# A change to a kernel

A Trainium2 kernel in raw Bass. Each change is traced through the code before it is run; then its result is given, and at the end why.

## The inputs

From the reference program:

~~~python
kernel_name = 'mk_flamingo_gated_d1_seqx_r4_3ad7b4'
~~~

The reference program's inputs, by name, type and shape:

~~~text
x: float32 [32, 100, 256]
ctx_1024: float32 [32, 361, 256]
mask_BxSxS2_bf1: bool [32, 100, 361]
g_xattn: float32 [1]
g_ffn: float32 [1]
L0_xattn_Wq: float32 [256, 256]
L0_xattn_bq: float32 [256]
L0_xattn_Wk: float32 [256, 256]
L0_xattn_bk: float32 [256]
L0_xattn_Wv: float32 [256, 256]
L0_xattn_bv: float32 [256]
L0_xattn_Wo: float32 [256, 256]
L0_xattn_bo: float32 [256]
L0_ffn_q_w: float32 [1024, 256]
L0_ffn_k_w: float32 [1024, 256]
L0_ffn_v_w: float32 [64, 256, 128]
L0_ffn_o_w: float32 [64, 128, 256]
L0_ffn_sel_v_w: float32 [64, 256]
L0_ffn_sel_o_w: float32 [64, 256]
L0_ffn_route_scale: float32 [1]
~~~

## The kernel

This version passes the check below. Parts that the changes do not touch are left out, as marked.

~~~python
from contextlib import ExitStack
import concourse.bass as bass
from concourse import mybir
F32 = mybir.dt.float32
F16 = mybir.dt.float16
U8 = mybir.dt.uint8
ALU = mybir.AluOpType
ACT = mybir.ActivationFunctionType
AX = mybir.AxisListType.X
NB, SQ, SK, D = 32, 100, 361, 256
T = NB * SQ
P = 128
NT = T // P
DC = D // P
XH, XD = 16, 16
XG = P // XD
KC = 3
KW = -(-SK // KC)
SKP = KC * KW
KL = SK - (KC - 1) * KW
H, E, PD = 8, 8, 128
HE = H * E
WS = 64.0
EPS = 1e-5
BIG = 3.4028234663852886e38
NW = 400
NC = T // NW
V_BANK = (2, 0, 1)
def at_least(eng, sem, value):
    if not isinstance(value, int) or value > 0:
        eng.wait_ge(sem, value)
def pass_wait(eng, passed):
    eng.sem_inc(passed, 1)
class Batch:
    def __init__(self, n, par, half):
        self.n, self.par, self.half = n, par, half
    def next(self):
        return Batch(self.n + 1, 1 - self.par, self.half + self.par)
    def before(self):
        return Batch(self.n - 1, 1 - self.par, self.half - (1 - self.par))
def fixed(n):
    return Batch(n, n % 2, n // 2)
def batches(eng, body):
    body(fixed(0))
    body(fixed(1))
    with eng.Fori(1, NB // 2 - 1) as i:
        body(Batch(2 * i, 0, i))
        body(Batch(2 * i + 1, 1, i))
    body(fixed(NB - 2))
    body(fixed(NB - 1))
def is_first(b):
    return isinstance(b.n, int) and b.n == 0
def is_last(b):
    return isinstance(b.n, int) and b.n == NB - 1
class Store:
    def __init__(self, nc, ctx):
        self.nc, self.ctx = nc, ctx
    def sbuf(self, name, shape, dt=F32):
        return self.ctx.enter_context(self.nc.sbuf_tensor(name, shape, dt))
    def psum(self, name, shape):
        return self.ctx.enter_context(self.nc.psum_tensor(name, shape, F32))
    def sem(self, name):
        return self.ctx.enter_context(self.nc.semaphore(name))
    def sems(self, name, n):
        return [self.sem(f"{name}_{i}") for i in range(n)]
def rstd_steps(dve, mv, std, rstd, half, s_step, s_std, base):
    var = mv[:, :, 1]
    dve.tensor_scalar(var, var, EPS, None, ALU.add).then_inc(s_step, 1)
# ... lines 69 to 85 left out
def stage_queries(nc, k, x, g_xattn, g_ffn, wq_t, bq, q_parts):
    with ExitStack() as ctx:
# ... lines 88 to 95 left out
        std, rstd, half = (m.sbuf(n, [P, NT]) for n in ("q_std", "q_rstd", "q_half"))
# ... lines 97 to 105 left out
        s_xn, s_t, s_xnt, s_q, s_hi, s_lo, s_out = (
            m.sem(f"q_s_{n}") for n in ("xn", "t", "xnt", "q", "hi", "lo", "out"))
        with nc.Block() as block:
            @block.sync
            def _(sp):
                for i in range(5):
                    sp.dma_start(xt[:, 5 * i:5 * i + 5, :],
                                 x[640 * i:640 * i + 640, :].rearrange("(t p) d -> p t d", p=P)
                                 ).then_inc(s_x[i], 16)
                sp.dma_start(wq[:, :, :], wq_t.rearrange("(c p) e -> p c e", p=P)).then_inc(s_w, 16)
                sp.dma_start(bqc[:, :], bq).then_inc(s_w, 16)
                for i, g in enumerate((g_xattn, g_ffn)):
                    sp.dma_start(k.tanh_g[:, i:i + 1], g.partition_broadcast(P)).then_inc(s_g, 16)
                for g in range(2):
                    cut = slice(g * T // 2, (g + 1) * T // 2)
                    sp.wait_ge(s_hi, DC * NC // 2 * (g + 1))
                    sp.dma_start(q_parts[0, :, cut].rearrange("(c p) t -> p c t", p=P),
                                 qhi[:, :, cut]).then_inc(s_out, 16)
                    sp.wait_ge(s_lo, DC * NC // 2 * (g + 1))
                    sp.dma_start(q_parts[1, :, cut].rearrange("(c p) t -> p c t", p=P),
                                 qlo[:, :, cut]).then_inc(s_out, 16)
                sp.wait_ge(s_out, 64)
            @block.gpsimd
            def _(pool):
                pool.memset(k.ident[:, :], 0.0).then_inc(s_id, 1)
                pool.wait_ge(s_id, 1)
                pool.affine_select(out=k.ident[:, :], in_=k.ident[:, :], compare_op=ALU.not_equal,
                                   fill=1.0, base=0, pattern=[[-1, P]],
                                   channel_multiplier=1).then_inc(s_id, 1)
            @block.vector
            def _(dve):
                for t in range(NT):
                    if t % 5 == 0:
                        dve.wait_ge(s_x[t // 5], 16)
                    dve.bn_stats(st[:, t, :], xt[:, t, :]).then_inc(s_st, 1)
                dve.wait_ge(s_st, NT)
                for t in range(NT):
                    dve.bn_aggr(mv[:, t, :], st[:, t, :]).then_inc(s_mv, 1)
                dve.wait_ge(s_mv, NT)
                rstd_steps(dve, mv, std, rstd, half, s_step, s_std, 0)
                def normalize(t, par):
                    at_least(dve, s_t, t - 1)
                    dve.tensor_scalar(xn[:, par, :], xt[:, t, :], mv[:, t, 0:1], rstd[:, t:t + 1],
                                      ALU.subtract, ALU.mult).then_inc(s_xn, 1)
                for t in range(NT):
                    normalize(t, t % 2)
                dve.wait_ge(s_w, 32)
                for n in range(DC * NC):
                    c, w = n % DC, n // DC
                    dve.wait_ge(s_hi, n + 1)
                    dve.scalar_tensor_tensor(
                        out=qlo[:, c, w * NW:(w + 1) * NW], in0=pq[:, n % 4, 0:NW],
                        scalar=bqc[:, c:c + 1], in1=qhi[:, c, w * NW:(w + 1) * NW],
                        op0=ALU.add, op1=ALU.subtract).then_inc(s_lo, 1)
            @block.scalar
            def _(act):
                act.wait_ge(s_g, 32)
                act.activation(k.tanh_g[:, :], k.tanh_g[:, :], ACT.Tanh).then_inc(s_tanh, 1)
                act.wait_ge(s_step, 1)
                act.activation(std[:, :], mv[:, :, 1], ACT.Sqrt).then_inc(s_std, 1)
                for t in range(NT):
                    act.wait_ge(s_t, t + 1)
                    act.activation(xnt[:, :, t * P:(t + 1) * P],
                                   pt[:, t % 2, 0:DC * P].rearrange("p (c n) -> p c n", c=DC),
                                   ACT.Copy).then_inc(s_xnt, 1)
                act.wait_ge(s_w, 32)
                for n in range(DC * NC):
                    c, w = n % DC, n // DC
                    act.wait_ge(s_q, n + 1)
                    act.activation(qhi[:, c, w * NW:(w + 1) * NW], pq[:, n % 4, 0:NW],
                                   ACT.Identity, bias=bqc[:, c:c + 1]).then_inc(s_hi, 1)
            @block.tensor
            def _(pe):
                pe.wait_ge(s_id, 2)
                for t in range(NT):
                    pe.wait_ge(s_xn, t + 1)
                    at_least(pe, s_xnt, t - 1)
                    for c in range(DC):
                        last = pe.transpose(pt[:, t % 2, c * P:(c + 1) * P],
                                            xn[:, t % 2, c * P:(c + 1) * P], k.ident[:, :])
                    last.then_inc(s_t, 1)
                pe.wait_ge(s_w, 32)
                pe.wait_ge(s_xnt, NT)
                for n in range(DC * NC):
                    c, w = n % DC, n // DC
                    at_least(pe, s_lo, n - 3)
                    for kc in range(DC):
                        last = pe.matmul(pq[:, n % 4, 0:NW], wq[:, kc, c * P:(c + 1) * P],
                                         xnt[:, kc, w * NW:(w + 1) * NW],
                                         start=kc == 0, stop=kc == DC - 1)
                    last.then_inc(s_q, 1)
def stage_cross(nc, k, x, ctx_t, mask, wk_t, bk, wv_t, bv, wo_t, bo, q_parts, k_parts, x1):
    with ExitStack() as ctx:
        m = Store(nc, ctx)
        wk, wv, wo = (m.sbuf(f"c_{n}", [P, DC, D]) for n in ("wk", "wv", "wo"))
        bkc, bvc = m.sbuf("c_bk", [P, DC]), m.sbuf("c_bv", [P, DC])
        bor = m.sbuf("c_bo", [1, D])
        ones = m.sbuf("c_ones", [P, P])
        bvb = m.sbuf("c_bvb", [P, DC, P])
        tgbo = m.sbuf("c_tgbo", [P, D])
        ctxb = m.sbuf("c_ctx", [P, 2, DC, SK])
# ... lines 207 to 214 left out
        x1b = m.sbuf("c_x1", [SQ, 2, D])
        sm = m.sbuf("c_sm", [SQ, 4, SK])
        nmax = m.sbuf("c_nmax", [SQ, 4])
        ex = m.sbuf("c_ex", [SQ, 4, SKP])
        ext = m.sbuf("c_ext", [KW, 4, KC * SQ])
# ... lines 220 to 222 left out
        rt = m.sbuf("c_rt", [P, DC * SQ])
        an = m.sbuf("c_an", [P, DC * SQ])
        p_s = m.psum("c_ps", [P, 2, 512])
        p_t = m.psum("c_pt", [P, 2, 512])
        p_a = m.psum("c_pa", [P, 512])
        p_p = m.psum("c_pp", [P, 3, 512])
        s_w, s_one, s_zero, s_bvb, s_bo, s_tg = (m.sem(f"c_s_{n}") for n in ("w", "one", "zero", "bvb", "bo", "tg"))
        s_ctx, s_kw, s_kst, s_qst, s_mask, s_x, s_st = (
            m.sems(f"c_s_{n}", 2) for n in ("ctx", "kw", "kst", "qst", "mask", "x", "st"))
        s_k, s_khi, s_klo, s_v, s_vz, s_mb, s_xb = (
            m.sem(f"c_s_{n}") for n in ("k", "khi", "klo", "v", "vz", "mb", "xb"))
        s_s, s_sm, s_ex, s_t, s_ext, s_pv = (m.sem(f"c_s_{n}") for n in ("s", "sm", "ex", "tr", "ext", "pv"))
        s_pass_dve, s_pass_pool, s_pass_sp = (m.sem(f"c_s_pass_{n}") for n in ("dve", "pool", "sp"))
        s_rd, s_rdx, s_r, s_rt, s_an, s_o, s_x1 = (
            m.sem(f"c_s_{n}") for n in ("rd", "rdx", "r", "rt", "an", "o", "x1"))
        with nc.Block() as block:
            @block.sync
            def _(sp):
                def load_ctx(b):
                    at_least(sp, s_v, KC * (b.n - 1))
                    sp.dma_start(ctxb[:, b.par, :, :],
                                 ctx_t[b.n, :, :].rearrange("(c p) s -> p c s", p=P)
                                 ).then_inc(s_ctx[b.par], 16)
                def load_queries(b):
                    at_least(sp, s_s, XH * (b.n - 1))
                    for ab in range(2):
                        for r in range(4):
                            row = 64 * ab + XD * r
                            src = q_parts[r // 2, :, bass.ds(b.n * SQ, SQ)].rearrange(
                                "(j a d) q -> a d j q", a=2, d=XD)
                            sp.dma_start(qst[row:row + XD, b.par, ab::2, :], src[ab]).then_inc(s_qst[b.par], 16)
                def load_rest(b):
                    at_least(sp, s_mb, b.n - 1)
                    pass_wait(sp, s_pass_sp)
                    sp.dma_start(mraw[:, b.par, :], mask[b.n, :, :]).then_inc(s_mask[b.par], 16)
                    at_least(sp, s_xb, b.n - 1)
                    sp.dma_start(xb[:, b.par, :], x[bass.ds(b.n * SQ, SQ), :]).then_inc(s_x[b.par], 16)
                def stack_keys(b):
                    for part, done, src in ((0, s_khi, khi), (1, s_klo, klo)):
                        sp.wait_ge(done, DC * (b.n + 1))
                        sp.dma_start(k_parts[b.par, part, :, :].rearrange("(c p) s -> p c s", p=P),
                                     src[:, b.par, :, :]).then_inc(s_kw[b.par], 16)
                    sp.wait_ge(s_kw[b.par], 32 * (b.half + 1))
                    at_least(sp, s_s, XH * (b.n - 1))
                    for ab in range(2):
                        for r in range(4):
                            row = 64 * ab + XD * r
                            src = k_parts[b.par, r % 2, :, :].rearrange("(j a d) s -> a d j s", a=2, d=XD)
                            sp.dma_start(kst[row:row + XD, b.par, :, :], src[ab]).then_inc(s_kst[b.par], 16)
                def store(b):
                    sp.wait_ge(s_x1, b.n + 1)
                    sp.dma_start(x1[bass.ds(b.n * SQ, SQ), :], x1b[:, b.par, :]).then_inc(s_st[b.par], 16)
                for dst, src in ((wk, wk_t), (wv, wv_t), (wo, wo_t)):
                    sp.dma_start(dst[:, :, :], src.rearrange("(c p) e -> p c e", p=P)).then_inc(s_w, 16)
                for dst, src in ((bkc, bk), (bvc, bv)):
                    sp.dma_start(dst[:, :], src).then_inc(s_w, 16)
                sp.dma_start(bor[:, :], bo.rearrange("(a n) -> a n", a=1)).then_inc(s_w, 16)
                load_ctx(fixed(0))
                load_ctx(fixed(1))
                load_rest(fixed(0))
                sp.wait_ge(s_zero, 1)
                load_queries(fixed(0))
                stack_keys(fixed(0))
                def body(b):
                    if not is_last(b):
                        n = b.next()
                        load_queries(n)
                        load_rest(n)
                        if not is_last(n):
                            load_ctx(n.next())
                        stack_keys(n)
                    if not is_first(b):
                        store(b.before())
                batches(sp, body)
                store(fixed(NB - 1))
                for par in range(2):
                    sp.wait_ge(s_st[par], 16 * NB // 2)
            @block.gpsimd
            def _(pool):
                pool.memset(qst[:, :, :, :], 0.0).then_inc(s_zero, 1)
                pool.memset(vz[:, :, :, :, :, :], 0.0).then_inc(s_zero, 1)
                pool.memset(ex[:, :, :], 0.0).then_inc(s_zero, 1)
                pool.wait_ge(s_tg, 1)
                def body(b):
                    pool.wait_ge(s_mask[b.par], 16 * (b.half + 1))
                    at_least(pool, s_sm, XH * (b.n - 1))
                    pass_wait(pool, s_pass_pool)
                    pool.tensor_scalar(mbias[:, b.par, :], mraw[:, b.par, :], BIG, -BIG,
                                       ALU.mult, ALU.add).then_inc(s_mb, 1)
                    pool.wait_ge(s_x[b.par], 16 * (b.half + 1))
                    at_least(pool, s_x1, b.n - 1)
                    pool.tensor_tensor(xbias[:, b.par, :], xb[:, b.par, :], tgbo[0:SQ, :],
                                       ALU.add).then_inc(s_xb, 1)
                batches(pool, body)
            @block.vector
            def _(dve):
                dve.memset(ones[:, :], 1.0).then_inc(s_one, 1)
                dve.wait_ge(s_w, 96)
                dve.wait_ge(s_one, 1)
                for c in range(DC):
                    dve.tensor_scalar(bvb[:, c, :], ones[:, :], bvc[:, c:c + 1], None,
                                      ALU.mult).then_inc(s_bvb, 1)
                dve.wait_ge(s_bo, 1)
                dve.tensor_scalar(tgbo[:, :], p_p[:, 2, 0:D], k.tanh_g[:, 0:1], None,
                                  ALU.mult).then_inc(s_tg, 1)
                def key_lo(b, c):
                    dve.wait_ge(s_khi, DC * b.n + c + 1)
                    at_least(dve, s_kw[b.par], 32 * b.half)
                    dve.scalar_tensor_tensor(out=klo[:, b.par, c, :], in0=p_p[:, c, 0:SK],
                                             scalar=bkc[:, c:c + 1], in1=khi[:, b.par, c, :],
                                             op0=ALU.add, op1=ALU.subtract).then_inc(s_klo, 1)
                def masked(b, h):
                    if h == 0:
                        dve.wait_ge(s_mb, b.n + 1)
                    dve.wait_ge(s_s, XH * b.n + h + 1)
                    at_least(dve, s_ex, XH * b.n + h - 3)
                    pass_wait(dve, s_pass_dve)
                    dve.tensor_tensor_reduce(
                        out=sm[:, h % 4, :], in0=p_s[0:SQ, h % 2, 0:SK], in1=mbias[:, b.par, :],
                        scale=-0.25, scalar=BIG, op0=ALU.add, op1=ALU.min,
                        accum_out=nmax[:, h % 4:h % 4 + 1]).then_inc(s_sm, 1)
                def copy_ext(b, h):
                    dve.wait_ge(s_t, XH * b.n + h + 1)
                    at_least(dve, s_pv, XH * b.n + h - 3)
                    dve.tensor_copy(ext[:, h % 4, :], p_t[0:KW, h % 2, 0:KC * SQ]).then_inc(s_ext, 1)
                def rden_spread(b):
                    dve.wait_ge(s_ex, XH * (b.n + 1))
                    dve.reciprocal(rden[:, :], den[:, b.par, :]).then_inc(s_rd, 1)
                    dve.wait_ge(s_rd, b.n + 1)
                    at_least(dve, s_r, b.n)
                    dve.tensor_copy(rdx[:, :, :], rden[:, :].unsqueeze(2).broadcast_to([SQ, XH, XD])
                                    ).then_inc(s_rdx, 1)
                def normalize(b):
                    dve.wait_ge(s_pv, XH * (b.n + 1))
                    dve.wait_ge(s_rt, b.n + 1)
                    at_least(dve, s_o, b.n)
                    dve.tensor_tensor(an[:, :], p_a[:, 0:DC * SQ], rt[:, :], ALU.mult).then_inc(s_an, 1)
                def residual(b):
                    dve.wait_ge(s_o, b.n + 1)
                    dve.wait_ge(s_xb, b.n + 1)
                    at_least(dve, s_st[b.par], 16 * b.half)
                    dve.scalar_tensor_tensor(out=x1b[:, b.par, :], in0=p_p[0:SQ, 2, 0:D],
                                             scalar=k.tanh_g[0:SQ, 0:1], in1=xbias[:, b.par, :],
                                             op0=ALU.mult, op1=ALU.add).then_inc(s_x1, 1)
                key_lo(fixed(0), 0)
                key_lo(fixed(0), 1)
                def body(b):
                    for i in range(XH + 4):
                        if i >= 4:
                            copy_ext(b, i - 4)
                        if i < XH:
                            masked(b, i)
                        if i in (1, 2) and not is_last(b):
                            key_lo(b.next(), i - 1)
                        if i == 4 and not is_first(b):
                            residual(b.before())
                        if i == XH + 1:
                            rden_spread(b)
                    normalize(b)
                batches(dve, body)
                residual(fixed(NB - 1))
            @block.scalar
            def _(act):
                def key_hi(b, c):
                    act.wait_ge(s_k, DC * b.n + c + 1)
                    at_least(act, s_kw[b.par], 32 * b.half)
                    act.activation(khi[:, b.par, c, :], p_p[:, c, 0:SK], ACT.Identity,
                                   bias=bkc[:, c:c + 1]).then_inc(s_khi, 1)
                def values(b, c):
                    if c == 0:
                        at_least(act, s_pv, XH * (b.n - 1))
                    act.wait_ge(s_v, KC * b.n + c + 1)
                    rows = KW if c < KC - 1 else KL
                    act.activation(vz[0:rows, b.par, c, :, 0:3:2, :],
                                   p_p[0:rows, V_BANK[c], 0:D].rearrange("p (j a d) -> p j a d", a=2, d=XD),
                                   ACT.Copy).then_inc(s_vz, 1)
                def exp(b, h):
                    if h == 0:
                        at_least(act, s_rd, b.n - 1)
                    act.wait_ge(s_sm, XH * b.n + h + 1)
                    at_least(act, s_t, XH * b.n + h - 3)
                    act.activation(ex[:, h % 4, 0:SK], sm[:, h % 4, :], ACT.Exp, scale=-1.0,
                                   bias=nmax[:, h % 4:h % 4 + 1],
                                   accum_out=den[:, b.par, h:h + 1]).then_inc(s_ex, 1)
                def copy_rt(b):
                    act.wait_ge(s_r, b.n + 1)
                    at_least(act, s_an, b.n)
                    act.activation(rt[:, :], p_p[:, 2, 0:DC * SQ], ACT.Copy).then_inc(s_rt, 1)
                act.wait_ge(s_zero, 3)
                key_hi(fixed(0), 0)
                key_hi(fixed(0), 1)
                for c in range(KC):
                    values(fixed(0), c)
                def body(b):
                    for i in range(XH + 3):
                        if i in (1, 2) and not is_last(b):
                            key_hi(b.next(), i - 1)
                        if i < XH:
                            exp(b, i)
                        if i == 5 and not is_last(b):
                            values(b.next(), 0)
                    if not is_last(b):
                        values(b.next(), 1)
                        values(b.next(), 2)
                    copy_rt(b)
                batches(act, body)
            @block.tensor
            def _(pe):
                def keys(b, c):
                    if c == 0:
                        pe.wait_ge(s_ctx[b.par], 16 * (b.half + 1))
                    at_least(pe, s_vz, KC * b.n - 1 + c)
                    for kc in range(DC):
                        last = pe.matmul(p_p[:, c, 0:SK], wk[:, kc, c * P:(c + 1) * P],
                                         ctxb[:, b.par, kc, :], start=kc == 0, stop=kc == DC - 1)
                    last.then_inc(s_k, 1)
                def values(b, c):
                    if c == 0:
                        at_least(pe, s_x1, b.n - 1)
                    else:
                        pe.wait_ge(s_klo, DC * b.n + c)
                    rows = KW if c < KC - 1 else KL
                    for kc in range(DC):
                        last = pe.matmul(p_p[0:rows, V_BANK[c], 0:D],
                                         ctxb[:, b.par, kc, c * KW:c * KW + rows], wv[:, kc, :],
                                         start=kc == 0, stop=kc == DC - 1)
                    last.then_inc(s_v, 1)
                def scores(b, h):
                    if h == 0:
                        pe.wait_ge(s_kst[b.par], 128 * (b.half + 1))
                        pe.wait_ge(s_qst[b.par], 128 * (b.half + 1))
                    at_least(pe, s_sm, XH * b.n + h - 1)
                    pe.matmul(p_s[0:SQ, h % 2, 0:SK], qst[:, b.par, h, :], kst[:, b.par, h // 2, :],
                              start=True, stop=True).then_inc(s_s, 1)
                def turn(b, h):
                    pe.wait_ge(s_ex, XH * b.n + h + 1)
                    at_least(pe, s_ext, XH * b.n + h - 1)
                    for c in range(KC):
                        last = pe.transpose(p_t[0:KW, h % 2, c * SQ:(c + 1) * SQ],
                                            ex[:, h % 4, c * KW:(c + 1) * KW], k.ident[0:SQ, 0:SQ])
                    last.then_inc(s_t, 1)
                def attend(b, h):
                    if h == 0:
                        pe.wait_ge(s_vz, KC * (b.n + 1))
                        at_least(pe, s_an, b.n)
                    pe.wait_ge(s_ext, XH * b.n + h + 1)
                    row, col, odd = 32 * (h % XG // 2), SQ * (h // XG), h % 2
                    for c in range(KC):
                        v = vz[:, b.par, c, h // 2, :, :].rearrange("p a d -> p (a d)")
                        last = pe.matmul(p_a[row:row + 32, col:col + SQ], v[:, XD * odd:XD * odd + 32],
                                         ext[:, h % 4, c * SQ:(c + 1) * SQ],
                                         start=odd == 0 and c == 0, stop=odd == 1 and c == KC - 1)
                    last.then_inc(s_pv, 1)
                def turn_rden(b):
                    pe.wait_ge(s_rdx, b.n + 1)
                    pe.wait_ge(s_vz, KC * b.n + KC + (0 if is_last(b) else 1))
                    at_least(pe, s_x1, b.n)
                    for c in range(DC):
                        src = rdx[:, c * XG:(c + 1) * XG, :].rearrange("p h d -> p (h d)")
                        last = pe.transpose(p_p[:, 2, c * SQ:(c + 1) * SQ], src, k.ident[0:SQ, 0:SQ])
                    last.then_inc(s_r, 1)
                def project(b):
                    pe.wait_ge(s_an, b.n + 1)
                    for c in range(DC):
                        last = pe.matmul(p_p[0:SQ, 2, 0:D], an[:, c * SQ:(c + 1) * SQ], wo[:, c, :],
                                         start=c == 0, stop=c == DC - 1)
                    last.then_inc(s_o, 1)
                pe.wait_ge(s_w, 96)
                pe.wait_ge(s_bvb, DC)
                for c in range(DC):
                    pe.matmul(p_p[:, 2, 0:D], bvb[:, c, :], wo[:, c, :], start=c == 0, stop=False)
                pe.matmul(p_p[:, 2, 0:D], ones[0:1, :], bor[:, :], start=False,
                          stop=True).then_inc(s_bo, 1)
                keys(fixed(0), 0)
                keys(fixed(0), 1)
                pe.wait_ge(s_tg, 1)
                for c in range(KC):
                    values(fixed(0), c)
                def body(b):
                    for i in range(XH + 5):
                        if i < XH:
                            scores(b, i)
                        if i in (0, 1) and not is_last(b):
                            keys(b.next(), i)
                        if i == 2 and not is_first(b):
                            project(b.before())
                        if i == 4 and not is_last(b):
                            values(b.next(), 0)
                        if 3 <= i < XH + 3:
                            turn(b, i - 3)
                        if i in (XH, XH + 1) and not is_last(b):
                            values(b.next(), i - XH + 1)
                        if i >= 5:
                            attend(b, i - 5)
                        if i == XH + 3:
                            turn_rden(b)
                batches(pe, body)
                project(fixed(NB - 1))
def stage_experts_in(nc, k, x1, sel_t, q_t, k_t, v_t, rs, qk_out, v_out):
    with ExitStack() as ctx:
        m = Store(nc, ctx)
# ... lines 524 to 531 left out
        std, rstd, half = (m.sbuf(n, [P, NT]) for n in ("e_std", "e_rstd", "e_half"))
# ... lines 533 to 548 left out
        p_t = m.psum("e_pt", [P, 2, 512])
# ... lines 550 to 555 left out
        s_whi, s_wlo, s_xn, s_t, s_xhi, s_xlo, s_l, s_p, s_g = (
            m.sem(f"e_s_{n}") for n in ("whi", "wlo", "xn", "tr", "xhi", "xlo", "l", "p", "g"))
# ... lines 558 to 561 left out
        NG = NT * 2 * H
        QF = 4
        with nc.Block() as block:
            @block.sync
            def _(sp):
                for u in range(2):
                    sp.sem_inc(s_qo[u], 16)
                sp.dma_start(sst[:, :, :], sel_t.rearrange("(c p) e -> p c e", p=P)).then_inc(s_sel, 16)
                sp.dma_start(rsb[:, :], rs.partition_broadcast(P)).then_inc(s_rs, 16)
                for i in range(5):
                    sp.dma_start(x1t[:, 5 * i:5 * i + 5, :],
                                 x1[640 * i:640 * i + 640, :].rearrange("(t p) d -> p t d", p=P)
                                 ).then_inc(s_x[i], 16)
                sp.dma_start(wst[:, 0, :, :], q_t.rearrange("(c p) n -> p c n", p=P)).then_inc(s_wq, 16)
                sp.dma_start(wst[:, 1, :, :], k_t.rearrange("(c p) n -> p c n", p=P)).then_inc(s_wk, 16)
                with sp.Fori(0, H) as i:
                    for u in range(2):
                        sp.wait_ge(s_qe, QF + NC * (2 * i + u + 1))
                        sp.dma_start(qk_out[2 * i + u, :, :], qko[:, u, :]).then_inc(s_qo[u], 16)
                with sp.Fori(0, H // 2) as i:
                    for g in range(5):
                        sp.wait_ge(s_vo, 50 * i + 10 * (g + 1) + 2)
                        sp.dma_start(
                            v_out[640 * g:640 * g + 640, bass.ds(i * 2 * PD, 2 * PD)].rearrange(
                                "(t p) n -> p t n", p=P),
                            vout[:, 5 * g:5 * g + 5, :, :].rearrange("p t a d -> p t (a d)")
                        ).then_inc(s_vst[g], 16)
                for g in range(5):
                    sp.wait_ge(s_vst[g], 16 * (1 + H // 2))
                for u in range(2):
                    sp.wait_ge(s_qo[u], 16 * (H + 1))
# ... lines 593 to 819 left out
def stage_attention_out(nc, k, x1, qk, v, o_w, y):
    SCALE = PD ** -0.5 / WS ** 2
    GB = 4
    GC = GB * SQ
    NGR = NB // GB
    TT = 3
    ACT_PAIRS = ((3,), (1, 3), (1, 3))
    DVE_PAIRS = tuple(tuple(q for q in range(4) if q not in a) for a in ACT_PAIRS)
    ACT_TURN, DVE_TURN = sum(map(len, ACT_PAIRS)), sum(map(len, DVE_PAIRS))
    ACT_HEAD = NGR * ACT_TURN + len(ACT_PAIRS[-1])
    DVE_HEAD = NGR * DVE_TURN + len(DVE_PAIRS[-1])
    PIECES = NGR // 2
    PIECE = E * D // PIECES
    class Tile:
        def __init__(self, h, j, place, last=False):
# ... lines 835 to 838 left out
    def slot(x, r):
        return sum(map(len, ACT_PAIRS[:x.place])) + r
# ... lines 841 to 870 left out
    with ExitStack() as ctx:
# ... lines 872 to 875 left out
        ex, ext = m.sbuf("a_ex", [SQ, GC]), m.sbuf("a_ext", [SQ, GC])
# ... lines 877 to 882 left out
        p_s, p_t, p_c = (m.psum(f"a_p{n}", [P, 512]) for n in "stc")
        p_y = m.psum("o_py", [P, 4, 2, D])
        s_q, s_k, s_v = (m.sems(f"a_s_{n}", 2) for n in ("q", "k", "v"))
        s_s, s_mx, s_mxs, s_ex, s_rs, s_n, s_t, s_ext, s_c, s_hi, s_lo = (
            m.sem(f"a_s_{n}") for n in ("s", "mx", "mxs", "ex", "rs", "n", "t", "ext", "c", "hi", "lo"))
# ... lines 888 to 892 left out
        ACT_AHEAD, DVE_AHEAD = len(ACT_PAIRS[-1]), len(DVE_PAIRS[-1])
        POOL_AHEAD = 2 * ACT_HEAD
        with nc.Block() as block:
            @block.sync
            def _(sp):
                def load(b, h, j):
                    at_least(sp, s_s, b.n - 1)
                    pass_wait(sp, s_pass_sp)
                    tok = bass.ds(j * GC, GC)
                    sp.dma_start(qb[:, b.par, :], qk[h, :, tok]).then_inc(s_q[b.par], 16)
                    sp.dma_start(kb[:, b.par, :], qk[h + H, :, tok]).then_inc(s_k[b.par], 16)
                    at_least(sp, s_c, b.n - 1)
                    pass_wait(sp, s_pass_sp)
                    sp.dma_start(vb[:, b.par, :, :], v[tok, bass.ds(h * PD, PD)].rearrange(
                        "(i q) d -> q i d", i=GB)).then_inc(s_v[b.par], 16)
                sp.dma_start(wst[:, :], o_w[:, 0:E * D]).then_inc(s_w, 16)
                load(fixed(0), 0, 0)
                load(fixed(1), 0, 1)
                sp.dma_start(main[:, :, :], x1.rearrange("(t p) d -> p t d", p=P)).then_inc(s_x, 16)
                with sp.Fori(1, NGR // 2) as jj:
                    for u in range(2):
                        load(Batch(2 * jj + u, u, jj), 0, 2 * jj + u)
                with sp.Fori(1, H) as h:
                    sp.wait_ge(s_wlo, PIECES * h)
                    pass_wait(sp, s_pass_sp)
                    sp.dma_start(wst[:, :], o_w[:, bass.ds(h * E * D, E * D)]).then_inc(s_w, 16)
                    with sp.Fori(0, NGR // 2) as jj:
                        for u in range(2):
                            load(Batch(NGR * h + 2 * jj + u, u, NGR // 2 * h + jj), h, 2 * jj + u)
                for g in range(5):
                    sp.wait_ge(s_end, g + 1)
                    sp.dma_start(y[640 * g:640 * g + 640, :].rearrange("(t p) d -> p t d", p=P),
                                 main[:, 5 * g:5 * g + 5, :]).then_inc(s_y, 16)
                sp.wait_ge(s_y, 80)
            @block.gpsimd
            def _(pool):
                pool.memset(side[:, :, :], 0.0).then_inc(s_pool, POOL_AHEAD)
                def normalize(b):
                    pool.wait_ge(s_rs, b.n + 1)
                    rows = ex[:, :].rearrange("p (i s) -> p i s", i=GB)
                    pool.tensor_tensor(rows, rows, rsum[:, :].unsqueeze(2).broadcast_to([SQ, GB, SQ]),
                                       ALU.mult).then_inc(s_n, 1)
                def tile(h, buf, x):
                    pool.wait_ge(s_side, DVE_AHEAD + x.dve + len(DVE_PAIRS[x.place]))
                    for r in range(len(ACT_PAIRS[x.place])):
                        for j in range(2):
                            n = 2 * (x.act + r) + j
                            pool.wait_ge(s_av, 2 * ACT_AHEAD + n + 1)
                            pool.wait_ge(s_pool, POOL_AHEAD + n)
                            pass_wait(pool, s_pass_pool)
                            pool.tensor_tensor(side[:, x.t, :], side[:, x.t, :],
                                               tmp[:, slot(x, r), j, :], ALU.add).then_inc(s_pool, 1)
                def group(b, tiles):
                    for i, one in enumerate(tiles):
                        one()
                        if i == 0:
                            normalize(b)
                    if not tiles:
                        normalize(b)
                attention_alone(pool, group)
                heads(pool, group, tile, lambda h: None, lambda h, buf, jj: None, lambda: None)
# ... lines 954 to 968 left out
                def copy_ext(b):
                    dve.wait_ge(s_t, b.n + 1)
                    at_least(dve, s_c, b.n)
                    dve.tensor_copy(ext[:, :], p_t[0:SQ, 0:GC]).then_inc(s_ext, 1)
# ... lines 973 to 1067 left out
                def scores(b):
                    pe.wait_ge(s_q[b.par], 16 * (b.half + 1))
                    pe.wait_ge(s_k[b.par], 16 * (b.half + 1))
                    at_least(pe, s_ex, b.n)
                    for i in range(GB):
                        cut = slice(i * SQ, (i + 1) * SQ)
                        last = pe.matmul(p_s[0:SQ, cut], qb[:, b.par, cut], kb[:, b.par, cut],
                                         start=True, stop=True)
                    last.then_inc(s_s, 1)
                def turn(b):
                    pe.wait_ge(s_n, b.n + 1)
                    at_least(pe, s_ext, b.n)
                    for i in range(GB):
                        cut = slice(i * SQ, (i + 1) * SQ)
                        last = pe.transpose(p_t[0:SQ, cut], ex[:, cut], k.ident[0:SQ, 0:SQ])
                    last.then_inc(s_t, 1)
                def attend(b):
                    pe.wait_ge(s_v[b.par], 16 * (b.half + 1))
                    pe.wait_ge(s_ext, b.n + 1)
                    at_least(pe, s_lo, b.n)
                    for i in range(GB):
                        cut = slice(i * SQ, (i + 1) * SQ)
                        last = pe.matmul(p_c[:, cut], vb[:, b.par, i, :], ext[:, cut], start=True, stop=True)
                    last.then_inc(s_c, 1)
# ... lines 1092 to 1133 left out
    k.ident = m.sbuf("ident", [P, P])
    k.tanh_g = m.sbuf("tanh_g", [P, 2])
    k.gates = m.sbuf("gates", [P, NT * 2 * HE])
    return k
def flamingo(nc, x, ctx_t, mask, g_xattn, g_ffn, wq, bq, wk, bk, wv, bv, wo, bo, sel, qw, kw, vw, ow, rs, y):
    def scratch(name, shape, dt=F32):
        return nc.dram_tensor(name, shape, dt, kind="Internal").ap()
# ... lines 1141 to 1151 left out
def kernel(**inputs):
# ... lines 1153 to 1181 left out
    args = [nc.dram_tensor(n, a.shape, mybir.dt.from_np(a.dtype), kind="ExternalInput").ap()
            for n, a in ins.items()]
    y = nc.dram_tensor("y", (T, D), F32, kind="ExternalOutput").ap()
# ... lines 1185 to 1188 left out
~~~

## The check

Each version is built for the chip and then run in the instruction-level simulator with its race detector on. The run must end, and the outputs must be finite and agree with the reference within bounds. A version can fail by a data race, a semaphore race, a deadlock, NaN or inf, wrong values, a read of memory that it has not written, or a refusal by the build. The simulator fills memory that was never written with NaN and refuses most reads of bytes that still belong to an earlier tile. The race detector takes semaphore waits and drains, with what follows from them, as order. Queue order serves between TensorE's matmuls and transposes, except in the row-tile case below; on another engine it does not order a compute instruction's write after an earlier compute instruction's read, whatever the distance. It also counts as data races, when nothing orders them, two engines on one PSUM bank and 32-partition quadrant, reads included; two matmuls from different row tiles of one tiling mode into one bank and quadrant; and two Pool instructions in which different Q7 cores both read or both write the same 16 partitions, the cores being counted from each operand's start partition. A wait on an engine's compute instruction covers its earlier compute instructions. Most reads of SBUF or PSUM bytes last written under another tensor's name are refused, padding included.

## Change 1, to the kernel above

~~~diff
--- before.py
+++ after.py
@@ -25,7 +25,6 @@
 BIG = 3.4028234663852886e38
 NW = 400
 NC = T // NW
-V_BANK = (2, 0, 1)
 def at_least(eng, sem, value):
     if not isinstance(value, int) or value > 0:
         eng.wait_ge(sem, value)
@@ -195,6 +194,14 @@
                                          start=kc == 0, stop=kc == DC - 1)
                     last.then_inc(s_q, 1)
 def stage_cross(nc, k, x, ctx_t, mask, wk_t, bk, wv_t, bv, wo_t, bo, q_parts, k_parts, x1):
+    LAG_T, LAG_C, LAG_A = 3, 4, 5
+    RT = 256
+    ACT_COPIES = (1, 4, 7, 10, 13, 15)
+    def lagging(b, i, lag, work):
+        if lag <= i < XH + lag:
+            work(b, i - lag)
+        elif i < lag and not is_first(b):
+            work(b.before(), i - lag + XH)
     with ExitStack() as ctx:
         m = Store(nc, ctx)
         wk, wv, wo = (m.sbuf(f"c_{n}", [P, DC, D]) for n in ("wk", "wv", "wo"))
@@ -224,17 +231,28 @@
         an = m.sbuf("c_an", [P, DC * SQ])
         p_s = m.psum("c_ps", [P, 2, 512])
         p_t = m.psum("c_pt", [P, 2, 512])
-        p_a = m.psum("c_pa", [P, 512])
-        p_p = m.psum("c_pp", [P, 3, 512])
+        p_a = m.psum("c_pa", [P, 2, 512])
+        p_p = m.psum("c_pp", [P, 2, 512])
         s_w, s_one, s_zero, s_bvb, s_bo, s_tg = (m.sem(f"c_s_{n}") for n in ("w", "one", "zero", "bvb", "bo", "tg"))
         s_ctx, s_kw, s_kst, s_qst, s_mask, s_x, s_st = (
             m.sems(f"c_s_{n}", 2) for n in ("ctx", "kw", "kst", "qst", "mask", "x", "st"))
         s_k, s_khi, s_klo, s_v, s_vz, s_mb, s_xb = (
             m.sem(f"c_s_{n}") for n in ("k", "khi", "klo", "v", "vz", "mb", "xb"))
-        s_s, s_sm, s_ex, s_t, s_ext, s_pv = (m.sem(f"c_s_{n}") for n in ("s", "sm", "ex", "tr", "ext", "pv"))
+        s_s, s_sm, s_ex, s_t, s_extd, s_exta, s_pv = (
+            m.sem(f"c_s_{n}") for n in ("s", "sm", "ex", "tr", "extd", "exta", "pv"))
         s_pass_dve, s_pass_pool, s_pass_sp = (m.sem(f"c_s_pass_{n}") for n in ("dve", "pool", "sp"))
         s_rd, s_rdx, s_r, s_rt, s_an, s_o, s_x1 = (
             m.sem(f"c_s_{n}") for n in ("rd", "rdx", "r", "rt", "an", "o", "x1"))
+        def wait_copy(eng, b, h):
+            if h < 0:
+                if is_first(b):
+                    return
+                b, h = b.before(), h + XH
+            by_act = sum(j in ACT_COPIES for j in range(h + 1))
+            if h in ACT_COPIES:
+                eng.wait_ge(s_exta, len(ACT_COPIES) * b.n + by_act)
+            else:
+                eng.wait_ge(s_extd, (XH - len(ACT_COPIES)) * b.n + h + 1 - by_act)
         with nc.Block() as block:
             @block.sync
             def _(sp):
@@ -323,7 +341,7 @@
                     dve.tensor_scalar(bvb[:, c, :], ones[:, :], bvc[:, c:c + 1], None,
                                       ALU.mult).then_inc(s_bvb, 1)
                 dve.wait_ge(s_bo, 1)
-                dve.tensor_scalar(tgbo[:, :], p_p[:, 2, 0:D], k.tanh_g[:, 0:1], None,
+                dve.tensor_scalar(tgbo[:, :], p_a[:, 0, 0:D], k.tanh_g[:, 0:1], None,
                                   ALU.mult).then_inc(s_tg, 1)
                 def key_lo(b, c):
                     dve.wait_ge(s_khi, DC * b.n + c + 1)
@@ -342,9 +360,11 @@
                         scale=-0.25, scalar=BIG, op0=ALU.add, op1=ALU.min,
                         accum_out=nmax[:, h % 4:h % 4 + 1]).then_inc(s_sm, 1)
                 def copy_ext(b, h):
+                    if h in ACT_COPIES:
+                        return
                     dve.wait_ge(s_t, XH * b.n + h + 1)
                     at_least(dve, s_pv, XH * b.n + h - 3)
-                    dve.tensor_copy(ext[:, h % 4, :], p_t[0:KW, h % 2, 0:KC * SQ]).then_inc(s_ext, 1)
+                    dve.tensor_copy(ext[:, h % 4, :], p_t[0:KW, h % 2, 0:KC * SQ]).then_inc(s_extd, 1)
                 def rden_spread(b):
                     dve.wait_ge(s_ex, XH * (b.n + 1))
                     dve.reciprocal(rden[:, :], den[:, b.par, :]).then_inc(s_rd, 1)
@@ -356,31 +376,35 @@
                     dve.wait_ge(s_pv, XH * (b.n + 1))
                     dve.wait_ge(s_rt, b.n + 1)
                     at_least(dve, s_o, b.n)
-                    dve.tensor_tensor(an[:, :], p_a[:, 0:DC * SQ], rt[:, :], ALU.mult).then_inc(s_an, 1)
+                    dve.tensor_tensor(an[:, :], p_a[:, b.par, 0:DC * SQ], rt[:, :], ALU.mult).then_inc(s_an, 1)
                 def residual(b):
                     dve.wait_ge(s_o, b.n + 1)
                     dve.wait_ge(s_xb, b.n + 1)
                     at_least(dve, s_st[b.par], 16 * b.half)
-                    dve.scalar_tensor_tensor(out=x1b[:, b.par, :], in0=p_p[0:SQ, 2, 0:D],
+                    dve.scalar_tensor_tensor(out=x1b[:, b.par, :], in0=p_a[0:SQ, b.par, 0:D],
                                              scalar=k.tanh_g[0:SQ, 0:1], in1=xbias[:, b.par, :],
                                              op0=ALU.mult, op1=ALU.add).then_inc(s_x1, 1)
                 key_lo(fixed(0), 0)
                 key_lo(fixed(0), 1)
                 def body(b):
-                    for i in range(XH + 4):
-                        if i >= 4:
-                            copy_ext(b, i - 4)
-                        if i < XH:
-                            masked(b, i)
-                        if i in (1, 2) and not is_last(b):
-                            key_lo(b.next(), i - 1)
-                        if i == 4 and not is_first(b):
+                    for i in range(XH):
+                        lagging(b, i, LAG_C, copy_ext)
+                        masked(b, i)
+                        if i in (3, 5) and not is_last(b):
+                            key_lo(b.next(), i // 2 - 1)
+                        if i == 2 and not is_first(b):
+                            rden_spread(b.before())
+                        if i == 7 and not is_first(b):
+                            normalize(b.before())
+                        if i == 10 and not is_first(b):
                             residual(b.before())
-                        if i == XH + 1:
-                            rden_spread(b)
-                    normalize(b)
                 batches(dve, body)
-                residual(fixed(NB - 1))
+                last = fixed(NB - 1)
+                for i in range(XH, XH + LAG_C):
+                    lagging(last, i, LAG_C, copy_ext)
+                rden_spread(last)
+                normalize(last)
+                residual(last)
             @block.scalar
             def _(act):
                 def key_hi(b, c):
@@ -394,7 +418,7 @@
                     act.wait_ge(s_v, KC * b.n + c + 1)
                     rows = KW if c < KC - 1 else KL
                     act.activation(vz[0:rows, b.par, c, :, 0:3:2, :],
-                                   p_p[0:rows, V_BANK[c], 0:D].rearrange("p (j a d) -> p j a d", a=2, d=XD),
+                                   p_p[0:rows, c % 2, 0:D].rearrange("p (j a d) -> p j a d", a=2, d=XD),
                                    ACT.Copy).then_inc(s_vz, 1)
                 def exp(b, h):
                     if h == 0:
@@ -407,46 +431,57 @@
                 def copy_rt(b):
                     act.wait_ge(s_r, b.n + 1)
                     at_least(act, s_an, b.n)
-                    act.activation(rt[:, :], p_p[:, 2, 0:DC * SQ], ACT.Copy).then_inc(s_rt, 1)
+                    act.activation(rt[:, :], p_a[:, b.par, RT:RT + DC * SQ], ACT.Copy).then_inc(s_rt, 1)
                 act.wait_ge(s_zero, 3)
                 key_hi(fixed(0), 0)
                 key_hi(fixed(0), 1)
                 for c in range(KC):
                     values(fixed(0), c)
+                def copy_ext(b, h):
+                    if h not in ACT_COPIES:
+                        return
+                    act.wait_ge(s_t, XH * b.n + h + 1)
+                    at_least(act, s_pv, XH * b.n + h - 3)
+                    act.activation(ext[:, h % 4, :], p_t[0:KW, h % 2, 0:KC * SQ], ACT.Copy
+                                   ).then_inc(s_exta, 1)
                 def body(b):
-                    for i in range(XH + 3):
-                        if i in (1, 2) and not is_last(b):
-                            key_hi(b.next(), i - 1)
-                        if i < XH:
-                            exp(b, i)
-                        if i == 5 and not is_last(b):
-                            values(b.next(), 0)
-                    if not is_last(b):
-                        values(b.next(), 1)
-                        values(b.next(), 2)
-                    copy_rt(b)
+                    for i in range(XH):
+                        lagging(b, i, LAG_C, copy_ext)
+                        if i in (2, 4) and not is_last(b):
+                            key_hi(b.next(), i // 2 - 1)
+                        if i == 6 and not is_first(b):
+                            copy_rt(b.before())
+                        exp(b, i)
+                        if i in (8, 12, 14) and not is_last(b):
+                            values(b.next(), (8, 12, 14).index(i))
                 batches(act, body)
+                last = fixed(NB - 1)
+                for i in range(XH, XH + LAG_C):
+                    lagging(last, i, LAG_C, copy_ext)
+                copy_rt(last)
             @block.tensor
             def _(pe):
-                def keys(b, c):
-                    if c == 0:
-                        pe.wait_ge(s_ctx[b.par], 16 * (b.half + 1))
-                    at_least(pe, s_vz, KC * b.n - 1 + c)
-                    for kc in range(DC):
-                        last = pe.matmul(p_p[:, c, 0:SK], wk[:, kc, c * P:(c + 1) * P],
-                                         ctxb[:, b.par, kc, :], start=kc == 0, stop=kc == DC - 1)
-                    last.then_inc(s_k, 1)
-                def values(b, c):
-                    if c == 0:
-                        at_least(pe, s_x1, b.n - 1)
-                    else:
-                        pe.wait_ge(s_klo, DC * b.n + c)
+                def keys(b, c, kc):
+                    if kc == 0:
+                        if c == 0:
+                            pe.wait_ge(s_ctx[b.par], 16 * (b.half + 1))
+                        at_least(pe, s_vz, KC * b.n - c)
+                    last = pe.matmul(p_p[:, c, 0:SK], wk[:, kc, c * P:(c + 1) * P],
+                                     ctxb[:, b.par, kc, :], start=kc == 0, stop=kc == DC - 1)
+                    if kc == DC - 1:
+                        last.then_inc(s_k, 1)
+                def values(b, c, kc):
+                    if kc == 0:
+                        if c == KC - 1:
+                            pe.wait_ge(s_vz, KC * b.n + 1)
+                        else:
+                            pe.wait_ge(s_klo, DC * b.n + c + 1)
                     rows = KW if c < KC - 1 else KL
-                    for kc in range(DC):
-                        last = pe.matmul(p_p[0:rows, V_BANK[c], 0:D],
-                                         ctxb[:, b.par, kc, c * KW:c * KW + rows], wv[:, kc, :],
-                                         start=kc == 0, stop=kc == DC - 1)
-                    last.then_inc(s_v, 1)
+                    last = pe.matmul(p_p[0:rows, c % 2, 0:D],
+                                     ctxb[:, b.par, kc, c * KW:c * KW + rows], wv[:, kc, :],
+                                     start=kc == 0, stop=kc == DC - 1)
+                    if kc == DC - 1:
+                        last.then_inc(s_v, 1)
                 def scores(b, h):
                     if h == 0:
                         pe.wait_ge(s_kst[b.par], 128 * (b.half + 1))
@@ -456,7 +491,7 @@
                               start=True, stop=True).then_inc(s_s, 1)
                 def turn(b, h):
                     pe.wait_ge(s_ex, XH * b.n + h + 1)
-                    at_least(pe, s_ext, XH * b.n + h - 1)
+                    wait_copy(pe, b, h - 2)
                     for c in range(KC):
                         last = pe.transpose(p_t[0:KW, h % 2, c * SQ:(c + 1) * SQ],
                                             ex[:, h % 4, c * KW:(c + 1) * KW], k.ident[0:SQ, 0:SQ])
@@ -464,60 +499,62 @@
                 def attend(b, h):
                     if h == 0:
                         pe.wait_ge(s_vz, KC * (b.n + 1))
-                        at_least(pe, s_an, b.n)
-                    pe.wait_ge(s_ext, XH * b.n + h + 1)
+                        at_least(pe, s_x1, b.n - 1)
+                    wait_copy(pe, b, h)
                     row, col, odd = 32 * (h % XG // 2), SQ * (h // XG), h % 2
                     for c in range(KC):
                         v = vz[:, b.par, c, h // 2, :, :].rearrange("p a d -> p (a d)")
-                        last = pe.matmul(p_a[row:row + 32, col:col + SQ], v[:, XD * odd:XD * odd + 32],
+                        last = pe.matmul(p_a[row:row + 32, b.par, col:col + SQ], v[:, XD * odd:XD * odd + 32],
                                          ext[:, h % 4, c * SQ:(c + 1) * SQ],
                                          start=odd == 0 and c == 0, stop=odd == 1 and c == KC - 1)
                     last.then_inc(s_pv, 1)
                 def turn_rden(b):
                     pe.wait_ge(s_rdx, b.n + 1)
-                    pe.wait_ge(s_vz, KC * b.n + KC + (0 if is_last(b) else 1))
-                    at_least(pe, s_x1, b.n)
                     for c in range(DC):
                         src = rdx[:, c * XG:(c + 1) * XG, :].rearrange("p h d -> p (h d)")
-                        last = pe.transpose(p_p[:, 2, c * SQ:(c + 1) * SQ], src, k.ident[0:SQ, 0:SQ])
+                        last = pe.transpose(p_a[:, b.par, RT + c * SQ:RT + (c + 1) * SQ], src, k.ident[0:SQ, 0:SQ])
                     last.then_inc(s_r, 1)
-                def project(b):
-                    pe.wait_ge(s_an, b.n + 1)
-                    for c in range(DC):
-                        last = pe.matmul(p_p[0:SQ, 2, 0:D], an[:, c * SQ:(c + 1) * SQ], wo[:, c, :],
-                                         start=c == 0, stop=c == DC - 1)
-                    last.then_inc(s_o, 1)
+                def project(b, c):
+                    if c == 0:
+                        pe.wait_ge(s_an, b.n + 1)
+                    last = pe.matmul(p_a[0:SQ, b.par, 0:D], an[:, c * SQ:(c + 1) * SQ], wo[:, c, :],
+                                     start=c == 0, stop=c == DC - 1)
+                    if c == DC - 1:
+                        last.then_inc(s_o, 1)
                 pe.wait_ge(s_w, 96)
                 pe.wait_ge(s_bvb, DC)
                 for c in range(DC):
-                    pe.matmul(p_p[:, 2, 0:D], bvb[:, c, :], wo[:, c, :], start=c == 0, stop=False)
-                pe.matmul(p_p[:, 2, 0:D], ones[0:1, :], bor[:, :], start=False,
+                    pe.matmul(p_a[:, 0, 0:D], bvb[:, c, :], wo[:, c, :], start=c == 0, stop=False)
+                pe.matmul(p_a[:, 0, 0:D], ones[0:1, :], bor[:, :], start=False,
                           stop=True).then_inc(s_bo, 1)
-                keys(fixed(0), 0)
-                keys(fixed(0), 1)
+                for n in range(DC * DC):
+                    keys(fixed(0), n // DC, n % DC)
                 pe.wait_ge(s_tg, 1)
-                for c in range(KC):
-                    values(fixed(0), c)
+                for n in range(KC * DC):
+                    values(fixed(0), n // DC, n % DC)
+                ahead = {0: (keys, 0, 0), 1: (keys, 0, 1), 2: (keys, 1, 0), 3: (keys, 1, 1),
+                         6: (values, 0, 0), 7: (values, 0, 1), 10: (values, 1, 0), 11: (values, 1, 1),
+                         12: (values, 2, 0), 13: (values, 2, 1)}
+                behind = {5: (turn_rden,), 8: (project, 0), 9: (project, 1)}
                 def body(b):
-                    for i in range(XH + 5):
-                        if i < XH:
-                            scores(b, i)
-                        if i in (0, 1) and not is_last(b):
-                            keys(b.next(), i)
-                        if i == 2 and not is_first(b):
-                            project(b.before())
-                        if i == 4 and not is_last(b):
-                            values(b.next(), 0)
-                        if 3 <= i < XH + 3:
-                            turn(b, i - 3)
-                        if i in (XH, XH + 1) and not is_last(b):
-                            values(b.next(), i - XH + 1)
-                        if i >= 5:
-                            attend(b, i - 5)
-                        if i == XH + 3:
-                            turn_rden(b)
+                    for i in range(XH):
+                        scores(b, i)
+                        if i in ahead and not is_last(b):
+                            work, *args = ahead[i]
+                            work(b.next(), *args)
+                        if i in behind and not is_first(b):
+                            work, *args = behind[i]
+                            work(b.before(), *args)
+                        lagging(b, i, LAG_T, turn)
+                        lagging(b, i, LAG_A, attend)
                 batches(pe, body)
-                project(fixed(NB - 1))
+                last = fixed(NB - 1)
+                for i in range(XH, XH + LAG_A):
+                    lagging(last, i, LAG_T, turn)
+                    lagging(last, i, LAG_A, attend)
+                turn_rden(last)
+                for c in range(DC):
+                    project(last, c)
 def stage_experts_in(nc, k, x1, sel_t, q_t, k_t, v_t, rs, qk_out, v_out):
     with ExitStack() as ctx:
         m = Store(nc, ctx)
~~~

### Trace

1. Hunks in order.
- V_BANK is removed. LAG_T/C/A = 3, 4, 5, RT = 256, ACT_COPIES and `lagging` are added.
- PSUM: `p_a` goes from one bank to two (by batch parity), `p_p` from three to two. `s_ext` splits into `s_extd` and `s_exta`, with `wait_copy`.
- DVE: `tgbo`, `normalize` and `residual` read `p_a`. `copy_ext` skips six heads. `rden_spread` and `normalize` move into the next batch's body, and `residual`, already there, moves from iteration 4 to 10.
- ACT: values read bank `c % 2`, `copy_rt` reads `p_a` columns 256..455, and there is a new `copy_ext`.
- PE: keys, values and project are cut per `kc`, waits change, turn and attend run across the batch edge, and an epilogue is added.

2. Space and names. PSUM banks are `p_s` 2, `p_t` 2, `p_a` 2, `p_p` 2, which is 8 of 8. The `rt` region ends at 256 + 200 = 456 of 512. Every printed use of `p_p` bank 2 and of the cross stage's `s_ext` is replaced. The inner `last` names are local to their functions. The ACT copy reads PSUM and writes fp32 SBUF, which ScalarE may do.

3. Are the `wait_copy` counts right? ACT takes 1, 4, 7, 10, 13, 15 (6); DVE takes 10. For h = 14 the wait is `s_extd` ≥ 10n + 15 − 5 = 10n + 10, the tenth DVE copy. For h = 15 it is `s_exta` ≥ 6n + 6. For h = 4: 6n + 2. With h = −2 it becomes h = 14 of `b.before()`; batch 0 returns at once. One engine increments each semaphore in order, so no foreign increment can satisfy a wait.

4. `p_t` and `ext`. turn(h) into bank h % 2 waits for copy(h−2), the only reader of that bank. copy(h) into `ext` slot h % 4 waits `s_pv` ≥ 16n + h − 3, so attend(h−4) is done, and attend(h−4) itself waited for its own copy. A DVE copy and an ACT copy of one slot are thereby ordered through PE. Neighbouring copies h and h+1 use different banks.

5. `p_p` with two banks. keys(n,0) waits `s_vz` ≥ 3n, covering values(n−1,2), the last user of bank 0. keys(n,1) waits 3n − 1, covering values(n−1,1) in bank 1. values(n,0) waits `s_klo` ≥ 2n + 1 and values(n,1) waits 2n + 2; `key_lo` follows `key_hi` on the same bank, so both readers are finished. values(n,2) returns to bank 0 and waits `s_vz` ≥ 3n + 1, the ACT copy of values 0. No two engines meet on a bank. Splitting by `kc` leaves each group uninterrupted in its own bank: the matmuls in between go to `p_s`, `p_t` or `p_a`.

6. `p_a`: who uses bank n % 2 over batch n? attend(n) runs from body n iteration 5 to body n+1 iteration 4. `turn_rden(n)` follows at iteration 5, placed before attend(n+1,0), which uses the other bank. ACT `copy_rt(n)` waits `s_r`; DVE `normalize(n)` waits `s_pv` and `s_rt`; `project(n)` waits `s_an`; `residual(n)` waits `s_o`. The next user, attend(n+2,0), waits `s_x1` ≥ n + 1, residual(n)'s increment. The removed waits in `turn_rden` (`s_vz`, `s_x1`) guarded `p_p` bank 2, no longer used; attend's `s_x1` wait stands in. The old `s_an` wait in attend is implied by the same `s_x1`.

7. Written bits in `p_a`. The Trainium skill's PSUM page says a first matmul clears the bits of the whole bank on the quadrants it writes. Could `turn_rden` or project clear bits that attend still needs? All 16 heads of that batch precede `turn_rden` on PE, and matmuls complete in program order. project(n−1) at iterations 8 and 9 interleaves with attend(n,3) and attend(n,4), but in the other bank. Heads 0 and 1 share a quadrant, with start only on head 0; head 8 begins column 100 after they finish. The clear affects bits, not data, so `normalize` still reads columns 0..199.

8. Startup. The bias product goes to `p_a` bank 0; `s_bo` orders DVE's `tgbo` read; PE waits `s_tg` before values and so before attend(0,0). keys(0,·) have waits of 0 and −1, both skipped. values(0,2) waits `s_vz` ≥ 1, which ACT supplies after its `key_hi` calls.

9. SBUF hazards from the moved work.
- `rden`: reciprocal(b) overwrites what the earlier `tensor_copy` reads, and DVE queue order does not cover that. Between them `normalize(b−1)` waits `s_rt`, which follows `s_r` and `s_rdx` of that copy; ordered.
- `rdx` waits `s_r` ≥ b.n; `rt` waits `s_an`; `an` waits `s_o`.
- `den` has two parities; exp(b,0) waits `s_rd` ≥ b − 1, reciprocal(b−2).
- `vz`: ACT values for b+1 wait `s_pv` ≥ 16·b, all attends of b−1, which end at PE iteration 4.
- `xbias` waits `s_x1` ≥ b − 1; `x1b` waits `s_st`.
- `ctxb`: `s_v` rises only on the final `kc`.

10. Is there a cycle of waits? Steady body b:
- PE iteration i needs masked(i−2), exp(i−3) and copy(i−5), the last at DVE or ACT iteration i−1.
- DVE and ACT iteration i need turn(i−4), from PE iteration i−1; masked(i) needs scores(i), issued first in PE iteration i; exp(i) needs masked(i).
- Keys: PE 0–3, ACT `key_hi` at 2 and 4, DVE `key_lo` at 3 and 5 (5 // 2 − 1 = 1).
- Values: PE 6–7, 10–13; ACT 8, 12, 14. PE 12 needs ACT 8. PE 0 of the next body needs ACT 14.
- Tail of b−1: spread at DVE 2, `turn_rden` at PE 5, `copy_rt` at ACT 6 before exp(6), normalize at DVE 7, project at PE 8–9, residual at DVE 10.
Every dependence points to an earlier iteration, or to an earlier place within one.

11. Batch edge. PE iteration 0 runs turn(b−1,13), needing copy 11 from DVE iteration 15 of the previous body. ACT iteration 1 copies 13, ACT iteration 3 copies 15; turn 15 at PE iteration 2 needs copy 13 from ACT iteration 1. SP in body b stacks keys for b+1 (ready after DVE 5), then stores b−1 after residual at DVE 10. scores(b+1,0) needs only the stack. residual(b−1) waits for store(b−3), issued two bodies earlier. Pool's mask for b+1 follows `xbias(b)`, which needs residual(b−2) from body b−1. No loop.

12. Epilogue. DVE and ACT run i = 16..19, heads 12..15. PE runs 16..20: turn for 13..15, attend for 11..15. Then come spread, `turn_rden`, `copy_rt`, normalize, both project calls and residual, each once. `s_x1` reaches 32, so the last store goes out.

13. The unseen lines hold other stages and some buffer declarations; the shapes used here match earlier uses. The riskiest new access is `turn_rden` and project sharing `p_a` banks with attend without their old waits. It is closed by `at_least(pe, s_x1, b.n - 1)` in attend, with `s_rt`, `s_an` and `s_o` in between. No fault was found; a pass is expected.

Verdict before the run: it passes the check (chance of passing: 88 in 100).

### Result

The version passed the check.

## Why change 1 passed

A near version failed with a data race:

~~~text
PsumBankConflict: PSUM bank conflict (core 0): DVE READ(c_pa) and the earlier PE WRITE(c_pa) both use PSUM bank 4, partitions 32-63, and nothing orders them: the earlier instruction is PE instruction #257 and engine DVE is only synchronized with PE instructions through #250.
Prior Instruction I-2553 :  PE Matmult out=[dt.float32@c_pa_set+16640:[[512, 32], [1, 100]]] in=[dt.float32@c_ext_set+800:[[1200, 121], [1, 100]], dt.float32@c_v_set+1968:[[2304, 121], [1, 32]]] start_tensor_calc=False stop_tensor_calc=False tile_size=(128, 32) tile_position=(0, 32)  update:S[c_s_pv]++1
[cut]
~~~

From that version to this one (the hunks that bear on the fault; 9 others are left out):

~~~diff
--- before.py
+++ after.py
@@ -231,6 +232,6 @@
         p_s = m.psum("c_ps", [P, 2, 512])
         p_t = m.psum("c_pt", [P, 2, 512])
-        p_a = m.psum("c_pa", [P, 2, 256])
-        p_p = m.psum("c_pp", [P, 3, 512])
+        p_a = m.psum("c_pa", [P, 2, 512])
+        p_p = m.psum("c_pp", [P, 2, 512])
         s_w, s_one, s_zero, s_bvb, s_bo, s_tg = (m.sem(f"c_s_{n}") for n in ("w", "one", "zero", "bvb", "bo", "tg"))
         s_ctx, s_kw, s_kst, s_qst, s_mask, s_x, s_st = (
@@ -499,5 +500,5 @@
                     if h == 0:
                         pe.wait_ge(s_vz, KC * (b.n + 1))
-                        at_least(pe, s_an, b.n - 1)
+                        at_least(pe, s_x1, b.n - 1)
                     wait_copy(pe, b, h)
                     row, col, odd = 32 * (h % XG // 2), SQ * (h // XG), h % 2
~~~

The change could most easily break where batch b's `attend` accumulates while batch b−1's tail (`turn_rden`, `copy_rt`, `normalize`, `project`, `residual`) still uses `p_a`. `p_a = m.psum("c_pa", [P, 2, 512])` keeps it right: 512 fp32 values fill one 2 KiB bank, so each parity has its own. `at_least(pe, s_x1, b.n - 1)` then holds attend of b until residual of b−2 has left the same bank.

The near version has `[P, 2, 256]`, so both parities lie in one 2 KiB bank, the message's bank 4. Its PE write at offset 16640 is 32 × 512 + 256: partition 32, parity 1. The `c_ext` offset 800 (2 × 300 + 200) gives slot 2, third key chunk, and the `c_v` offset gives the even head of the second pair: head 2 of an odd batch, likely batch 1. No printed hunk shows that version's DVE reads of `c_pa`; since its `p_p` still has three banks, the reader is most likely `normalize` of another batch. That read waits for the earlier batch's heads, and of the earlier reads of `c_pa` attend waited only for `s_an` of b−2, so nothing ordered the pair.

The deciding rule is the checker's, as the message shows: two engines on one bank and quadrant need an order, even at disjoint columns. The Trainium skill's PSUM page reports the same collision on trn2.

The trace in hindsight. The forecast was right. Step 6 decided it, with step 7: the tail of batch n and attend of n+1 are in different banks, and `s_x1` guards the reuse. Three statements are false. Step 1, "keys, values and project are cut per `kc`": `project(b, c)` is cut per `c`. Step 11, "scores(b+1,0) needs only the stack": `scores` also waits for `s_qst` at 128 * (b.half + 1), and for `s_sm` at 16(b+1) − 1. Step 6, "The old `s_an` wait in attend is implied by the same `s_x1`": the old wait was `s_an` ≥ b.n, normalize of b−1, while `s_x1` ≥ b.n − 1 implies only normalize of b−2; the old wait could go because b−1 now uses the other bank. None of the three alters the outcome. Step 13 credits the semaphore chain; the bank per parity, the part the near version lacked, is named only in steps 1, 6 and 7. The pass settles the cycle search of steps 10 and 11 in the simulator. Step 13 rests in part on buffer shapes in left-out lines.

To carry over. When a tail of one batch is moved under the next batch's matmuls by doubling a PSUM tensor, compute the bytes per parity: the halves must lie in different 2 KiB banks, or every cross-engine pair in a shared bank and quadrant needs a wait. Then check that the reuse wait names the last reader of that same bank.
